# A change to a kernel

A Trainium2 kernel in raw Bass. Each change is traced through the code before it is run; then its result is given, and at the end why.

## The inputs

From the reference program:

~~~python
kernel_name = 'mk_macaron_d2_jaxref_r8_83d8ac'
~~~

The reference program's inputs, by name, type and shape:

~~~text
L0_attn_x: float32 [16, 512, 128]
L0_attn_Wq: float32 [128, 128]
L0_attn_bq: float32 [128]
L0_attn_Wk: float32 [128, 128]
L0_attn_bk: float32 [128]
L0_attn_Wv: float32 [128, 128]
L0_attn_bv: float32 [128]
L0_attn_Wo: float32 [128, 128]
L0_attn_bo: float32 [128]
L0_ffn_router_w: float32 [128, 8]
L0_ffn_w1: float32 [8, 128, 256]
L0_ffn_w3: float32 [8, 128, 256]
L0_ffn_w2: float32 [8, 256, 128]
L1_attn_ln_w: float32 [128]
L1_attn_ln_b: float32 [128]
L1_attn_W_qkv: float32 [128, 384]
L1_attn_b_qkv: float32 [384]
L1_attn_W_proj: float32 [128, 128]
L1_attn_b_proj: float32 [128]
L1_ffn_Wg: float32 [128, 8]
L1_ffn_bg: float32 [8]
L1_ffn_W1: float32 [8, 128, 512]
L1_ffn_b1: float32 [8, 512]
L1_ffn_W2: float32 [8, 512, 128]
L1_ffn_b2: float32 [8, 128]
~~~

## The kernel

This version passes the check below. Parts that the changes do not touch are left out, as marked.

~~~python
from contextlib import ExitStack
import concourse.bass as bass
from concourse import mybir
ALU = mybir.AluOpType
ACT = mybir.ActivationFunctionType
F32 = mybir.dt.float32
F16 = mybir.dt.float16
BF16 = mybir.dt.bfloat16
AX = mybir.AxisListType.X
P = 128
D = 128
T = 512
NS = T // P
NH = 16
DH = D // NH
NG = 4
HG = NH // NG
ST = P // HG
MROW = 3 * DH
E = 8
WIN = 32
QB = P - WIN
NB = -(-T // QB)
HB = NB // 2
PADL = WIN
TP = NB * QB
TK = PADL + TP
WS = 64.0
LN_EPS = 1e-5
NEG = -1e30
SCALE = DH ** -0.5
SLOTS = 2
POS = 16
STAGES = 6
MAINS = STAGES * SLOTS
KIND = ["ffn0", "win", "ffn0", "ffn1", "full", "ffn1"]
CH = {"ffn0": 2, "ffn1": 4}
LEAD = {"ffn0": 3, "ffn1": 3}
LAG = {"ffn0": dict(act=0, pool=1, dve=1), "ffn1": dict(act=2, pool=2, dve=2)}
LATE = dict(stats=5, moments=6, norm=8, norm2=9, xT=9, xh=10, xl=11, router=11, logits=12, rank=13, tanh=13,
            weights=14, combine=15, proj0=12, bias0=13, strip0=13, proj1=14, bias1=15, strip1=15)
EARLY = dict(stats=3, moments=4, norm=6, norm2=7, xT=7, xh=8, xl=9, router=9, logits=10, rank=11, tanh=11,
             weights=12, combine=13, proj0=10, bias0=11, strip0=11, proj1=12, bias1=13, strip1=13)
FULL = dict(stats=3, moments=4, norm=5, norm2=6, xT=8, xh=9, xl=9, proj0=10, bias0=11, strip0=11, proj1=12,
            bias1=13, strip1=13)
def kind(n):
    return KIND[n // SLOTS]
def is_ffn(n):
    return kind(n).startswith("ffn")
def hook_of(n, pos, step):
    if n + 1 < MAINS and kind(n + 1) == "full":
        return pos == FULL.get(step)
    return pos == (EARLY if n < 1 or is_ffn(n - 1) else LATE)[step]
FF = [n for n in range(MAINS) if is_ffn(n)]
AT = [n for n in range(MAINS) if not is_ffn(n)]
CBASE = [sum(E * CH[kind(m)] for m in FF if m < n) for n in range(MAINS + 1)]
LNBASE = [sum(2 if kind(m) == "full" else 1 for m in range(n)) for n in range(MAINS + 1)]
C0 = E * CH["ffn0"]
TILES = {"win": NB // HB, "full": NS}
UNITS = {k: HG * t for k, t in TILES.items()}
UBASE = [sum(NG * UNITS[kind(m)] for m in AT if m < n) for n in range(MAINS + 1)]
LATER = 7
PER_GROUP = (POS - 3 - LATER) // (NG - 1)
LITTLE = 22
DVE_STEPS = 158
def build(nc, x, Wq, bq, Wk, bk, Wv, bv, Wo, bo, rw0, w1, w3, w2, lnw, lnb, Wqkv, bqkv, Wproj, bproj,
          Wg, bg, W1, b1, W2, b2, out):
    SEQS = x.shape[0]
    BODIES = SEQS // SLOTS
    F0, F1 = w1.shape[2], W1.shape[2]
    assert x.shape[1:] == (T, D) and F0 == CH["ffn0"] * P and F1 == CH["ffn1"] * P and SEQS % SLOTS == 0
    nc.disable_value_cache = True
    ctx = ExitStack()
    with ctx:
        def sb(name, shape, dt=F32):
            return ctx.enter_context(nc.sbuf_tensor(name, shape, dt))
        def sem(name):
            return ctx.enter_context(nc.semaphore(name))
# ... lines 79 to 90 left out
        lom = sb("lom", [P, 2])
        b1c = sb("b1c", [P, E * CH["ffn1"]])
        bvb = sb("bvb", [P, 2, D])
        bob = sb("bob", [P, 2, D])
# ... lines 95 to 124 left out
        hidden = sb("hidden", [P, 2, 4, T], F16)
        hi, lo = hidden[:, 0], hidden[:, 1]
        cbs = sb("cbs", [P, 2, T])
        yc = sb("yc", [P, 2, T])
# ... lines 129 to 141 left out
        gated, act = pT[:, 0:4], pT[:, 4:8]
        oT = sb("oT", [P, 2, TP])
        rec = sb("rec", [P, NS, HG])
        ao = sb("ao", [P, NS, NH, DH])
        aT = sb("aT", [P, 2, T], F16)
        small = zz
        smallT = xn[:, 0]
        rows = acc[0:1].rearrange("p a (b d) -> p (a b) d", d=D)
        qkrow = xn[0:1, 1]
        brow = hidden[0:1].rearrange("p a b c -> p (a b c)").bitcast(F32).rearrange(
            "p (l k n) -> p l k n", l=2, k=2)
        stage = pT[:].rearrange("p (a b) c -> p a (b c)", a=2)
        rstage = sb("rstage", [P, 2, E])
        b1st = sb("b1st", [E * CH["ffn1"], P])
        b2st = sb("b2st", [2 * E, D])
        lrow = sb("lrow", [1, 2, P])
        ones = sb("ones", [1, P])
        U = ctx.enter_context(nc.psum_tensor("U", [P, 4, T], F32))
        Y = ctx.enter_context(nc.psum_tensor("Y", [P, 2, T], F32))
        T0 = ctx.enter_context(nc.psum_tensor("T0", [P, T], F32))
        T1 = ctx.enter_context(nc.psum_tensor("T1", [P, T], F32))
        T0h = T0[:].bitcast(F16)
        T1h = T1[:].bitcast(F16)
        per_body, loop_sems = {}, []
        def signal(name, times):
            s = sem(name)
            per_body[s.name] = times
            loop_sems.append(s)
            return s
        NFF, NAT = len(FF), len(AT)
        s_xin = [sem("xin_loaded0"), sem("xin_loaded1")]
        s_out = sem("out_stored")
        s_var = signal("variance_ready", LNBASE[MAINS])
        s_rstd = signal("rstd_ready", LNBASE[MAINS])
        s_xn = signal("norm_ready", MAINS)
        s_n2 = signal("second_norm_ready", SLOTS)
        s_rb = signal("residual_biased", NAT)
        s_xt = signal("normT_in_psum", MAINS)
        s_xh = signal("normT_hi_ready", MAINS)
        s_xl = signal("normT_lo_ready", MAINS)
        s_lg = signal("logits_in_psum", NFF)
        s_ls = signal("logits_shifted", NFF)
        s_ex = signal("router_exp_ready", NFF)
        s_c2 = signal("combine_ready", NFF)
        s_cp = signal("combineT_in_psum", NFF)
        s_ct = signal("combineT_ready", NFF)
        s_up = signal("up_in_psum", CBASE[MAINS])
        s_gt = signal("gate_in_psum", NFF // 2 * C0)
        s_si = signal("silu_ready", NFF // 2 * C0)
        s_pr = signal("gated_ready", NFF // 2 * C0)
        s_hi = signal("gated_hi_ready", NFF // 2 * C0)
        s_hf = signal("hidden_ready", NFF // 2 * E * CH["ffn1"])
        s_lo = signal("hidden_lo_ready", CBASE[MAINS])
        s_dn = signal("down_done", CBASE[MAINS])
        s_cb = signal("combine_bcast_in_psum", NFF * E)
        s_cs = signal("combine_bcast_ready", NFF * E)
        s_yc = signal("weighted_ready", NFF * E)
        s_ac = signal("accumulated", NFF * E)
        s_b2 = signal("bias2_in_psum", NFF // 2)
        s_b2c = signal("bias2_ready", NFF // 2)
        s_fin = signal("result_in_psum", MAINS)
        s_x = signal("residual_done", MAINS)
        s_pj = signal("proj_in_psum", NAT * 2 * NG)
        s_pb = signal("proj_biased", NAT * 2 * NG)
        s_qs = signal("q_strips_ready", NAT * NG)
        s_kt = signal("k_strips_unmasked", NAT * NG)
        s_k0 = signal("first_k_masked", NAT)
        s_kz = signal("k_masked", NAT * (NG - 1))
        s_vp = signal("v_in_psum", NAT)
        s_v = signal("v_ready", NAT)
        s_sa = signal("scores_for_max", UBASE[MAINS])
        s_mx = signal("max_taken", UBASE[MAINS])
        s_mp = signal("neg_max_ready", NAT * NG)
        s_mt = signal("neg_maxT_in_psum", NAT * NG)
        s_qm = signal("q_with_max_ready", NAT * NG)
        s_sc = signal("scores_in_psum", UBASE[MAINS])
        s_pe = signal("probs_ready", UBASE[MAINS])
        s_pv = signal("probs_used", UBASE[MAINS] // HG)
        s_o = signal("attn_outT_ready", NAT * NG)
        s_ot = signal("attn_out_in_psum", NAT * NG)
        s_ao = signal("attn_out_normed", NAT * NG)
        s_at = signal("attnT_in_psum", NAT)
        s_ah = signal("attnT_hi_ready", NAT)
        s_al = signal("attnT_lo_ready", NAT)
        s_dve = signal("vector_step", DVE_STEPS)
        s_gp = signal("gpsimd_step", 2 * SLOTS)
        s_ld = sem("weights_loaded")
        s_big = [sem("stage_loaded0"), sem("stage_loaded1")]
        s_su = sem("setup_vector_step")
        s_sg = sem("setup_gpsimd_step")
        s_sp = sem("setup_product_in_psum")
        s_go = sem("setup_done")
        s_rows = sem("setup_rows_identities_ready")
        s_hs = sem("setup_hi_ready")
        s_los = sem("setup_lo_ready")
        def count(it, s, n):
            return it * per_body[s.name] + max(n, 0) + 1
        def chunk(n, q):
            return CBASE[n] + q
        def fi(n):
            return FF.index(n)
        def ai(n):
            return AT.index(n)
        def glu(n, q):
            return fi(n) * C0 + q
        def plain(n, q):
            return (fi(n) - NFF // 2) * E * CH["ffn1"] + q
        def unit(n, g, u):
            return UBASE[n] + g * UNITS[kind(n)] + u
        def tile(n, g, t):
            return UBASE[n] // HG + g * TILES[kind(n)] + t
        def ends(n, q):
            per = E * CH[kind(n)] // POS
            return q // per if q % per == per - 1 else None
        def follows(n):
            return 0 < n < MAINS and is_ffn(n - 1) and is_ffn(n)
        def behind(n, q, engine):
            k = q - LAG[kind(n)][engine]
            return ends(n, k) if 0 <= k < E * CH[kind(n)] else None
        def expert_at(n, q, lag):
            C = CH[kind(n)]
            return (q - lag) // C if 0 <= q - lag < E * C and (q - lag) % C == C - 1 else None
        def within(n, g, u):
            nu = UNITS[kind(n)]
            if g == NG - 1:
                return {nu * (k + 1) // 8 - 1: POS - LATER + k for k in range(LATER)}.get(u)
            return {nu // 4: 3 + PER_GROUP * g, nu * 3 // 4 - 1: 4 + PER_GROUP * g}.get(u)
        def beside(n, u):
            first = [2, 3, "V", 4, 5, 6, 7]
            d = 2 if kind(n) == "full" else 1
            return ([first[u // d]] if u >= 0 and u % d == d - 1 and u // d < 7 else []) + \
                ([("hook", k) for k, at in ((0, d), (1, 5 * d)) if u == at])
        def bank(p):
            return T1[:] if p < 2 else U[:, 2 + p % 2]
        def xres(n):
            return xin[:, n % SLOTS] if n < SLOTS else xw[:, n % SLOTS]
        def flat(ap):
            return ap.rearrange("p a b -> p (a b)")
        def strip(j):
            return slice(ST * j, ST * (j + 1))
# ... lines 282 to 288 left out
        def row(v):
            return v.rearrange("(a n) -> a n", a=1)
        SETUP_DONE = 3
# ... lines 292 to 313 left out
            def load(it):
                for a in range(SLOTS):
                    sp.wait_ge(s_x, count(it, s_x, a + 1))
                    sp.dma_start(xin[:, a], xv[bass.ds((it + 1) * SLOTS + a, 1)].rearrange(
                        "o p s d -> p (o s) d")).then_inc(s_xin[a], 16)
            def store(it):
                for a in range(SLOTS):
                    sp.wait_ge(s_x, count(it, s_x, MAINS - SLOTS + a + 1))
                    sp.dma_start(ov[bass.ds(it * SLOTS + a, 1)].rearrange("o p s d -> p (o s) d"),
                                 xw[:, a]).then_inc(s_out, 16)
# ... lines 324 to 329 left out
        def _(pe):
            mm = nc.tensor.matmul
            def product(o, weights, moving, first=True, last=True, **kw):
                terms = [(0, 0), (1, 0), (0, 1)]
                for k, (i, j) in enumerate(terms):
                    ins = mm(o, weights(i), moving(j), start=first and k == 0, stop=last and k == 2, **kw)
                return ins
            def tokens(a, j):
                return xT[:, a, j, PADL:PADL + T]
            def turn(ps, src, width, ident_, at):
                return nc.tensor.transpose(ps[:, at:at + width], src, ident_)
# ... lines 341 to 353 left out
            ins.then_inc(s_sp, 1)
            nc.tensor.transpose(Y[:, 0, 0:E * CH["ffn1"]], b1st[:], ident[0:E * CH["ffn1"], 0:E * CH["ffn1"]])\
              .then_inc(s_sp, 1)
            pe.wait_ge(s_go, SETUP_DONE)
            def hook(it, n, pos):
                b, m = n - 1, n + 1
                if b >= 0 and is_ffn(b) and pos == 2:
                    pe.wait_ge(s_ac, count(it, s_ac, (fi(b) + 1) * E))
                    if n < MAINS and is_ffn(n):
                        pe.wait_ge(s_ct, count(it, s_ct, fi(n) + 1))
                    elif n < MAINS:
                        pe.wait_ge(s_pb, count(it, s_pb, ai(n) * 2 * NG + 2))
                    for s in range(NS):
                        ins = turn(T1, acc[:, b % 2, s * P:(s + 1) * P], P, ident[:], s * P)
                    ins.then_inc(s_fin, 1)
                if b >= 0 and not is_ffn(b):
                    i, l = ai(b), 0 if kind(b) == "win" else 1
                    if pos == 0:
                        pe.wait_ge(s_o, count(it, s_o, (i + 1) * NG))
                        if is_ffn(n):
                            pe.wait_ge(s_ct, count(it, s_ct, fi(n) + 1))
                        else:
                            pe.wait_ge(s_pb, count(it, s_pb, ai(n) * 2 * NG + 2))
                        for s in range(NS):
                            ins = turn(T1, oT[:, (NG - 1) % 2, s * P:(s + 1) * P], P, ident[:], s * P)
                        ins.then_inc(s_ot, 1)
                    if pos == 2:
                        pe.wait_ge(s_ao, count(it, s_ao, (i + 1) * NG))
                        for s in range(NS):
                            ins = turn(T1, flat(ao[:, s]), P, ident[:], s * P)
                        ins.then_inc(s_at, 1)
                    if pos == 4:
                        pe.wait_ge(s_al, count(it, s_al, i + 1))
                        for s in range(NS):
                            ins = product(T1[:, s * P:(s + 1) * P], lambda i_: aT[:, i_, s * P:(s + 1) * P],
                                          lambda j: wo[:, l, j])
                        ins.then_inc(s_fin, 1)
                if m >= MAINS:
                    return
                if hook_of(n, pos, "xT"):
                    pe.wait_ge(s_xn, count(it, s_xn, m + 1))
                    for s in range(NS):
                        ins = turn(T1, xn[:, m % 2, s], P, ident[:], s * P)
                    ins.then_inc(s_xt, 1)
                if hook_of(n, pos, "router") and is_ffn(m):
                    pe.wait_ge(s_xl, count(it, s_xl, m + 1))
                    r = 0 if kind(m) == "ffn0" else 1
                    for s in range(NS):
                        at = PADL + s * P
                        ins = product(T1[:, s * E:(s + 1) * E], lambda i: xT[:, m % 2, i, at:at + P],
                                      lambda j: wr[:, r, j])
                    ins.then_inc(s_lg, 1)
                if hook_of(n, pos, "proj0") and not is_ffn(m):
                    pe.wait_ge(s_xl, count(it, s_xl, m + 1))
                    project(m, 0).then_inc(s_pj, 1)
                if hook_of(n, pos, "proj1") and not is_ffn(m):
                    pe.wait_ge(s_pb, count(it, s_pb, ai(m) * 2 * NG + 1))
                    project(m, 1).then_inc(s_pj, 1)
            def project(n, p):
                l, c = 0 if kind(n) == "win" else 1, ((p % 2) * NG + p // 2) * P
                return product(bank(p), lambda i_: wqk[:, l, i_, c:c + P], lambda j: tokens(n % 2, j))
            def y_read(it, n):
                if n and is_ffn(n - 1):
                    pe.wait_ge(s_yc, count(it, s_yc, (fi(n - 1) + 1) * E))
                elif n:
                    pe.wait_ge(s_o, count(it, s_o, (ai(n - 1) + 1) * NG))
            def t0_read(it, n):
                if n and is_ffn(n - 1):
                    pe.wait_ge(s_cs, count(it, s_cs, (fi(n - 1) + 1) * E))
                elif n:
                    pe.wait_ge(s_qm, count(it, s_qm, (ai(n - 1) + 1) * NG))
                    pe.wait_ge(s_ao, count(it, s_ao, (ai(n - 1) + 1) * NG - 1))
            def ffn(it, n):
                a, k = n % 2, kind(n)
                C, L, nch = CH[k], LEAD[k], E * CH[k]
                V = W2s if k == "ffn1" else w2s
                def cols(w, q):
                    return lambda i: w[:, i, q * P:(q + 1) * P]
                def ahead(m, q):
                    b, j = m % 2, q % 2
                    if kind(m) == "ffn0":
                        if q >= 2 or follows(m):
                            pe.wait_ge(s_si, count(it, s_si, glu(m, q) - 1))
                        product(U[:, 2 * j], cols(w1s, q), lambda i: tokens(b, i)).then_inc(s_gt, 1)
                        if q >= 2 or follows(m):
                            pe.wait_ge(s_pr, count(it, s_pr, glu(m, q) - 1))
                        product(U[:, 2 * j + 1], cols(w3s, q), lambda i: tokens(b, i)).then_inc(s_up, 1)
                        return
                    if q >= 4 or follows(m) and kind(m - 1) == "ffn1":
                        pe.wait_ge(s_lo, count(it, s_lo, chunk(m, q) - 3))
                    elif follows(m):
                        pe.wait_ge(s_pr, count(it, s_pr, glu(m, 0) - 1 + q // 2))
                    product(U[:, q % 4], cols(W1s, q), lambda i: tokens(b, i)).then_inc(s_up, 1)
                def combine():
                    pe.wait_ge(s_c2, count(it, s_c2, fi(n) + 1))
                    for s in range(NS):
                        ins = nc.tensor.transpose(T1h[0:2 * E, s * P:(s + 1) * P], c2[:, s], ident16[:])
                    ins.then_inc(s_cp, 1)
                def broadcast(e):
                    if e:
                        pe.wait_ge(s_cs, count(it, s_cs, fi(n) * E + e))
                    elif k == "ffn1":
                        pe.wait_ge(s_b2c, count(it, s_b2c, fi(n) - NFF // 2 + 1))
                    else:
                        pe.wait_ge(s_ct, count(it, s_ct, fi(n) + 1))
                        t0_read(it, n)
                    mm(T0[:], sel[:, e], cT[:, a], start=True, stop=True).then_inc(s_cb, 1)
                if not follows(n):
                    pe.wait_ge(s_xl, count(it, s_xl, n + 1))
                    for q in range(L):
                        ahead(n, q)
                    combine()
                    y_read(it, n)
                for q in range(nch):
                    e = q // C
                    if q + L < nch:
                        ahead(n, q + L)
                    elif follows(n + 1):
                        if q + L == nch:
                            pe.wait_ge(s_xl, count(it, s_xl, n + 2))
                        ahead(n + 1, q + L - nch)
                    if q == 1 and follows(n):
                        combine()
                    if k == "ffn1" and q == 2:
                        pe.wait_ge(s_ct, count(it, s_ct, fi(n) + 1))
                        t0_read(it, n)
                        mm(T0[:], b2s[:, 0], cT[:, a], start=True, stop=False)
                        mm(T0[:], b2s[:, 1], cT[:, a], start=False, stop=True).then_inc(s_b2, 1)
                    if q % C == 0 and (e >= 2 or follows(n)):
                        pe.wait_ge(s_yc, count(it, s_yc, fi(n) * E + e - 1))
                    pe.wait_ge(s_lo, count(it, s_lo, chunk(n, q) + 1))
                    Q = chunk(n, q)
                    product(Y[:, e % 2], cols(V, q), lambda j: (lo if j else hi)[:, Q % 4],
                            first=q % C == 0, last=q % C == C - 1).then_inc(s_dn, 1)
                    if q % C == C - 1:
                        broadcast(e)
                    if ends(n, q) is not None:
                        hook(it, n, ends(n, q))
            def attention(it, n):
                a, k, i = n % 2, kind(n), ai(n)
                l = 0 if k == "win" else 1
                full = k == "full"
                nu = UNITS[k]
                def keep_v():
                    y_read(it, n)
                    for b in range(NS if full else NB):
                        at = PADL + b * P if full else b * QB
                        o = Y[:, 0, b * P:(b + 1) * P] if full else Y[:, b // HB, (b % HB) * P:(b % HB + 1) * P]
                        ins = product(o, lambda i_: xT[:, a, i_, at:at + P], lambda j: wv[:, l, j])
                    ins.then_inc(s_vp, 1)
                def for_max(g, u):
                    pe.wait_ge(s_qs, count(it, s_qs, i * NG + g + 1))
                    if g == 0:
                        pe.wait_ge(s_k0, count(it, s_k0, i + 1))
                    else:
                        pe.wait_ge(s_kz, count(it, s_kz, i * (NG - 1) + g))
                    pe.wait_ge(s_mx, count(it, s_mx, unit(n, g, u) - 1))
                    t, h = u // HG, g * HG + u % HG
                    if full:
                        ins = mm(U[:, u % 2], q3[:, g, t * P:(t + 1) * P], kz[:, h, PADL:PADL + T],
                                 start=True, stop=True)
                    else:
                        mm(U[0:QB, u % 2, 0:HB * P], identb[:, 0:QB], flat(maskq[:, t]), start=True, stop=False)
                        for b in range(HB):
                            at = (t * HB + b) * QB
                            ins = mm(U[0:QB, u % 2, b * P:(b + 1) * P], q3[:, g, at:at + QB], kz[:, h, at:at + P],
                                     start=False, stop=b == HB - 1)
                    ins.then_inc(s_sa, 1)
                def scores(g, u):
                    pe.wait_ge(s_qm, count(it, s_qm, i * NG + g + 1))
                    pe.wait_ge(s_pe, count(it, s_pe, unit(n, g, u) - 1))
                    t, h = u // HG, g * HG + u % HG
                    if full:
                        ks = PADL + t * P
                        ins = mm(U[:, 2 + u % 2], kz[:, h, ks:ks + P], q3m[:, g % 2, 0:T], start=True, stop=True)
                    else:
                        mm(U[:, 2 + u % 2, 0:HB * QB], identb[:], flat(maskk[:, t]), start=True, stop=False)
                        for b in range(HB):
                            at = (t * HB + b) * QB
                            ins = mm(U[:, 2 + u % 2, b * QB:(b + 1) * QB], kz[:, h, at:at + P],
                                     q3m[:, g % 2, at:at + QB], start=False, stop=b == HB - 1)
                    ins.then_inc(s_sc, 1)
                def values(g, t):
# ... lines 537 to 551 left out
                def turn_max(g):
                    if g == 0:
                        t0_read(it, n)
                    pe.wait_ge(s_mp, count(it, s_mp, i * NG + g + 1))
                    pe.wait_ge(s_ao, count(it, s_ao, i * NG + g - 1))
                    for b in range(NS if full else NB):
                        w = P if full else QB
                        ins = nc.tensor.transpose(T0h[:, b * w:(b + 1) * w], mp[0:w, g % 2, b], ident16[0:w, 0:w])
                    ins.then_inc(s_mt, 1)
                def turn_out(g):
                    pe.wait_ge(s_o, count(it, s_o, i * NG + g + 1))
                    pe.wait_ge(s_qm, count(it, s_qm, i * NG + min(g + 2, NG)))
                    pe.wait_ge(s_ao, count(it, s_ao, i * NG + g))
                    for s in range(NS):
                        ins = turn(T0, oT[:, g % 2, s * P:(s + 1) * P], P, ident[:], s * P)
                    ins.then_inc(s_ot, 1)
# ... lines 568 to 596 left out
                        turn_max(g + 1)
            with pe.Fori(0, BODIES) as it:
                for pos in range(POS):
                    hook(it, -1, pos)
                for n in range(MAINS):
                    (ffn if is_ffn(n) else attention)(it, n)
                hook(it, MAINS, 2)
                pe.wait_ge(s_x, count(it, s_x, MAINS))
        @block.scalar
        def _(eng):
            activate = nc.scalar.activation
            def copy(o, i, scale=1.0):
                return activate(o, i, ACT.Copy, scale=scale)
            for k, (_, dst, c) in enumerate(big):
                eng.wait_ge(s_big[k % 2], 16 * (k // 2 + 1))
                copy(dst[:, 0, c:c + E * F0], stage[:, k % 2], WS).then_inc(s_hs, 1)
            eng.sem_inc(s_go, 1)
            eng.wait_ge(s_go, SETUP_DONE)
            def hook(it, n, pos):
                b, m = n - 1, n + 1
                if b >= 0 and not is_ffn(b) and pos == 3:
                    eng.wait_ge(s_at, count(it, s_at, ai(b) + 1))
                    copy(aT[:, 0], T1[:]).then_inc(s_ah, 1)
                if m >= MAINS:
                    return
                if hook_of(n, pos, "xh"):
                    eng.wait_ge(s_xt, count(it, s_xt, m + 1))
                    copy(xT[:, m % 2, 0, PADL:PADL + T], T1[:]).then_inc(s_xh, 1)
                if hook_of(n, pos, "tanh") and is_ffn(m):
                    eng.wait_ge(s_ls, count(it, s_ls, fi(m) + 1))
                    activate(flat(ex[:]), flat(cw[:]), ACT.Tanh, scale=0.5).then_inc(s_ex, 1)
                for p in range(2):
                    if hook_of(n, pos, "bias%d" % p) and not is_ffn(m):
                        biased(it, m, p)
            def biased(it, n, p):
                i, l = ai(n), 0 if kind(n) == "win" else 1
                eng.wait_ge(s_pj, count(it, s_pj, i * 2 * NG + p + 1))
                if p % 2 == 0:
                    eng.wait_ge(s_qs, count(it, s_qs, i * NG + p // 2))
                else:
                    eng.wait_ge(s_kt, count(it, s_kt, i * NG + p // 2))
                c = (p % 2) * NG + p // 2
                bias = qkb[:, l, c:c + 1]
                activate(qk32[:, p % 2], bank(p), ACT.Identity, bias=bias, scale=1 / WS)
                activate(qk16[:, p % 2], bank(p), ACT.Identity, bias=bias, scale=1 / WS).then_inc(s_pb, 1)
            def ffn(it, n):
                k, i = kind(n), fi(n)
                C, L, nch = CH[k], LEAD[k], E * CH[k]
                def silu(m, q):
                    eng.wait_ge(s_gt, count(it, s_gt, glu(m, q) + 1))
                    eng.wait_ge(s_pr, count(it, s_pr, glu(m, q) - 3))
                    activate(act[:, q % 4], U[:, 2 * (q % 2)], ACT.Silu, scale=1 / WS).then_inc(s_si, 1)
                def spread(e):
                    eng.wait_ge(s_yc, count(it, s_yc, i * E + e - 1))
                    eng.wait_ge(s_cb, count(it, s_cb, i * E + e + 1))
                    copy(cbs[:, e % 2], T0[:]).then_inc(s_cs, 1)
                if k == "ffn0" and not follows(n):
                    for q in range(L):
                        silu(n, q)
                lag = LAG[k]["act"]
                for q in range(nch + max(lag, 1)):
                    Q = chunk(n, q)
                    if q < nch:
                        eng.wait_ge(s_dn, count(it, s_dn, Q - 3))
                        if k == "ffn0":
                            eng.wait_ge(s_pr, count(it, s_pr, glu(n, q) + 1))
                            copy(hi[:, Q % 4], gated[:, Q % 4]).then_inc(s_hi, 1)
                            if q + L < nch:
                                silu(n, q + L)
                            elif follows(n + 1) and kind(n + 1) == k:
                                silu(n + 1, q + L - nch)
                        else:
                            eng.wait_ge(s_up, count(it, s_up, Q + 1))
                            bias = b1c[:, q:q + 1]
                            activate(hi[:, Q % 4], U[:, q % 4], ACT.Gelu_apprx_tanh, bias=bias, scale=1 / WS)
                            activate(U[:, q % 4], U[:, q % 4], ACT.Gelu_apprx_tanh, bias=bias, scale=1 / WS)\
                                .then_inc(s_hf, 1)
                            if q == 2 + L:
                                eng.wait_ge(s_fin, count(it, s_fin, n - 1))
                                eng.wait_ge(s_b2, count(it, s_b2, i - NFF // 2 + 1))
                                copy(acc[:, n % 2], T0[:]).then_inc(s_b2c, 1)
                    if k == "ffn0" and expert_at(n, q, 1) is not None:
                        spread(expert_at(n, q, 1))
                    if behind(n, q, "act") is not None:
                        hook(it, n, behind(n, q, "act"))
            def attention(it, n):
                k, i = kind(n), ai(n)
                l = 0 if k == "win" else 1
                full = k == "full"
                nu = UNITS[k]
                w = T if full else HB * QB
                def out(g):
                    eng.wait_ge(s_pv, count(it, s_pv, tile(n, g, nu // HG)))
                    eng.wait_ge(s_ot, count(it, s_ot, i * NG + g - 1))
                    if full:
                        copy(oT[:, g % 2, 0:T], Y[:, g % 2]).then_inc(s_o, 1)
                    else:
                        copy(oT[:, g % 2].rearrange("p (a b) -> p a b", a=2), Y[:, :, 0:w]).then_inc(s_o, 1)
                for u in range(nu):
                    for what in beside(n, u):
                        if type(what) is tuple:
                            hook(it, n, what[1])
                        elif what != "V":
                            biased(it, n, what)
                hook(it, n, 2)
                for g in range(NG):
                    for u in range(nu):
                        t, j = u // HG, u % HG
                        eng.wait_ge(s_sc, count(it, s_sc, unit(n, g, u) + 1))
                        eng.wait_ge(s_pv, count(it, s_pv, tile(n, g, t) - 1))
                        activate(pT[:, tile(n, g, t) % 2 * HG + j, 0:w], U[:, 2 + u % 2, 0:w], ACT.Exp, scale=SCALE)\
                            .then_inc(s_pe, 1)
                        if u == 1 and g:
                            out(g - 1)
                        if within(n, g, u) is not None:
                            hook(it, n, within(n, g, u))
                out(NG - 1)
            with eng.Fori(0, BODIES) as it:
                for pos in range(POS):
                    hook(it, -1, pos)
                for n in range(MAINS):
                    (ffn if is_ffn(n) else attention)(it, n)
        @block.gpsimd
        def _(pool):
            g = nc.gpsimd
            done = [0]
            def step(ins):
                done[0] += 1
                ins.then_inc(s_sg, 1)
                pool.wait_ge(s_sg, done[0])
            for t in (ident, ident16, identb):
                step(g.memset(t[:], 0.0))
                step(g.affine_select(out=t[:], in_=t[:], compare_op=ALU.not_equal, fill=1.0, base=0,
                                     pattern=[[-1, P]], channel_multiplier=1))
            pool.sem_inc(s_rows, 1)
# ... lines 732 to 735 left out
            def keep(t, base, pattern, mult):
                step(g.affine_select(out=t, in_=t, compare_op=ALU.is_ge, fill=NEG, base=base, pattern=pattern,
                                     channel_multiplier=mult))
# ... lines 739 to 767 left out
            def tiles(ap):
                return ap.unsqueeze(1).broadcast_to([P, NS, D])
            def ordered(it, ins):
                steps[0] += 1
                ins.then_inc(s_gp, 1)
                pool.wait_ge(s_gp, count(it, s_gp, steps[0]))
            def hook(it, n, pos):
                m, b = n + 1, n - 1
                if pos == 3 and b >= 0 and not is_ffn(b):
                    res, full = xw[:, b % 2], kind(b) == "full"
                    pool.wait_ge(s_xn, count(it, s_xn, b + 1))
                    ins = g.tensor_tensor(res, res, tiles(bob[:, 1 if full else 0]), ALU.add)
                    if full:
                        ordered(it, ins)
                        ins = g.tensor_tensor(res, res, zz[:, b % 2], ALU.add)
                    ins.then_inc(s_rb, 1)
                if m >= MAINS:
                    return
                if hook_of(n, pos, "norm2") and kind(m) == "full":
                    pool.wait_ge(s_n2, count(it, s_n2, m % 2 + 1))
                    ordered(it, g.tensor_tensor(xn[:, m % 2], xn[:, m % 2], tiles(lnwb[:]), ALU.mult))
                    g.tensor_tensor(xn[:, m % 2], xn[:, m % 2], tiles(lnbb[:]), ALU.add).then_inc(s_xn, 1)
                if hook_of(n, pos, "moments"):
                    pool.wait_ge(s_var, count(it, s_var, LNBASE[m] + 1))
                    g.tensor_tensor(rstd[:], ve[:], mhalf[:], ALU.pow).then_inc(s_rstd, 1)
                if hook_of(n, pos, "norm") and kind(m) == "full":
                    pool.wait_ge(s_var, count(it, s_var, LNBASE[m] + 2))
                    g.tensor_tensor(rstd[:], ve[:], mhalf[:], ALU.pow).then_inc(s_rstd, 1)
            def accumulate(it, n, e):
                i = fi(n)
                if e == 0:
                    pool.wait_ge(s_fin, count(it, s_fin, n - 1))
                    if kind(n) == "ffn1":
                        pool.wait_ge(s_b2c, count(it, s_b2c, i - NFF // 2 + 1))
                pool.wait_ge(s_yc, count(it, s_yc, i * E + e + 1))
                if e == 0 and kind(n) == "ffn0":
                    g.tensor_tensor(acc[:, n % 2], zero[:], yc[:, e % 2], ALU.add).then_inc(s_ac, 1)
                else:
                    pool.wait_ge(s_ac, count(it, s_ac, i * E + e))
                    g.tensor_tensor(acc[:, n % 2], acc[:, n % 2], yc[:, e % 2], ALU.add).then_inc(s_ac, 1)
            def beside_chunk(it, n, q):
                if expert_at(n, q, LEAD["ffn0"] + 1) is not None:
                    accumulate(it, n, expert_at(n, q, LEAD["ffn0"] + 1))
                if behind(n, q, "pool") is not None:
                    hook(it, n, behind(n, q, "pool"))
            def ffn(it, n):
                nch, tail = E * CH["ffn0"], LEAD["ffn0"] + 1
                last = n - 1 if follows(n) and kind(n - 1) == "ffn0" else None
                if kind(n) == "ffn0":
                    for q in range(nch):
                        Q = chunk(n, q)
                        pool.wait_ge(s_hi, count(it, s_hi, glu(n, q) + 1))
                        g.tensor_tensor(lo[:, Q % 4], gated[:, Q % 4], hi[:, Q % 4], ALU.subtract).then_inc(s_lo, 1)
                        if last is not None and q < tail:
                            beside_chunk(it, last, nch + q)
                        beside_chunk(it, n, q)
                elif last is not None:
                    for q in range(tail):
                        beside_chunk(it, last, nch + q)
                if kind(n) == "ffn0":
                    if not follows(n + 1):
                        for q in range(tail):
                            beside_chunk(it, n, nch + q)
                else:
                    for pos in range(2):
# ... lines 833 to 837 left out
            def attention(it, n):
                i = ai(n)
                for grp in range(1, NG):
                    pool.wait_ge(s_kt, count(it, s_kt, i * NG + grp + 1))
                    for j in range(HG):
                        ins = g.tensor_tensor(kz[:, grp * HG + j, PADL:PADL + T], k3[:, grp % 2],
                                              smask[:, j:j + 1].broadcast_to([P, T]), ALU.mult)
                    ins.then_inc(s_kz, 1)
                for pos in range(POS):
                    hook(it, n, pos)
# ... lines 848 to 854 left out
        def _(v):
            vec = nc.vector
            done = [0]
            def link(ins):
                done[0] += 1
                ins.then_inc(s_su, 1)
                v.wait_ge(s_su, done[0])
            def split(dst_hi, dst_lo, src, scale=WS):
                link(vec.tensor_scalar(dst_hi, src, scale, None, ALU.mult))
                link(vec.scalar_tensor_tensor(dst_lo, src, scale, dst_hi, ALU.mult, ALU.subtract))
            link(vec.memset(wqk[:], 0.0))
            link(vec.memset(brow, 0.0))
# ... lines 867 to 901 left out
            link(vec.tensor_copy(lom[:], U[:, 3, 4 * NG:4 * NG + 2]))
            link(vec.tensor_copy(b1c[:], Y[:, 0, 0:E * CH["ffn1"]]))
            for k, (_, dst, c) in enumerate(big):
                v.wait_ge(s_hs, k + 1)
                vec.scalar_tensor_tensor(dst[:, 1, c:c + E * F0], stage[:, k % 2], WS, dst[:, 0, c:c + E * F0],
                                         ALU.mult, ALU.subtract).then_inc(s_los, 1)
            v.wait_ge(s_los, len(big))
            v.sem_inc(s_go, 1)
            v.wait_ge(s_go, SETUP_DONE)
            steps = [0]
            def bcast(ap, n_, axis=2):
                shape = list(ap.shape)
                return ap.unsqueeze(axis).broadcast_to(shape[:axis] + [n_] + shape[axis:])
            def normed(it, ps, g):
                o = ps[:].rearrange("p (s j r) -> p s j r", j=HG, r=ST)
                steps[0] += 1
                vec.reciprocal(rec[:], o[:, :, :, DH]).then_inc(s_dve, 1)
                v.wait_ge(s_dve, count(it, s_dve, steps[0]))
                vec.tensor_tensor(ao[:, :, g * HG:(g + 1) * HG], o[:, :, :, 0:DH], bcast(rec[:], DH, 3),
                                  ALU.mult).then_inc(s_ao, 1)
            def hook(it, n, pos):
                m = n + 1
                def step(ins):
                    steps[0] += 1
                    ins.then_inc(s_dve, 1)
                    v.wait_ge(s_dve, count(it, s_dve, steps[0]))
                def statistics(src, tiles):
                    for s in tiles:
                        ins = vec.bn_stats(st6[:, s], src[:, s])
                    return ins
                def moments():
                    vec.memset(ve[:], 0.0)
                    for s in range(NS):
                        ins = vec.bn_aggr(mv[:, s], st6[:, s])
                    step(ins)
                    vec.tensor_scalar(ve[:], mv[:, :, 1], LN_EPS, None, ALU.add).then_inc(s_var, 1)
                def normalise(dst, src):
                    for s in range(NS):
                        ins = vec.tensor_scalar(dst[:, s], src[:, s], mv[:, s, 0:1], rstd[:, s:s + 1],
                                                ALU.subtract, ALU.mult)
                    return ins
                b = n - 1
# ... lines 944 to 949 left out
                if b >= 0 and not is_ffn(b):
# ... lines 951 to 954 left out
                    if pos == 3:
                        v.wait_ge(s_ah, count(it, s_ah, i + 1))
                        vec.tensor_tensor(aT[:, 1], T1[:], aT[:, 0], ALU.subtract).then_inc(s_al, 1)
                    if pos == 5:
                        v.wait_ge(s_rb, count(it, s_rb, i + 1))
# ... lines 960 to 985 left out
                if hook_of(n, pos, "xl"):
                    v.wait_ge(s_xh, count(it, s_xh, m + 1))
                    vec.tensor_tensor(xT[:, a, 1, PADL:PADL + T], T1[:], xT[:, a, 0, PADL:PADL + T],
                                      ALU.subtract).then_inc(s_xl, 1)
                if not is_ffn(m):
                    for p in range(2):
# ... lines 992 to 994 left out
                if hook_of(n, pos, "logits"):
                    v.wait_ge(s_lg, count(it, s_lg, fi(m) + 1))
                    logits = T1[:, 0:NS * E].rearrange("p (s e) -> p s e", e=E)
                    if kind(m) == "ffn0":
                        step(vec.tensor_scalar(lg[:], logits, 1 / WS, None, ALU.mult))
                    else:
                        step(vec.scalar_tensor_tensor(lg[:], logits, 1 / WS, bcast(bgb[:], NS, 1), ALU.mult,
                                                      ALU.add))
                    step(vec.tensor_reduce(mx[:], lg[:], AX, ALU.max))
                    vec.tensor_tensor(cw[:], lg[:], bcast(mx[:], E), ALU.subtract).then_inc(s_ls, 1)
                if hook_of(n, pos, "rank"):
                    other, own = bcast(lg[:], E, 2), bcast(lg[:], E, 3)
# ... lines 1007 to 1010 left out
                    vec.tensor_reduce(rank[:], gt[:], AX, ALU.add)
                if hook_of(n, pos, "weights"):
                    v.wait_ge(s_ex, count(it, s_ex, fi(m) + 1))
                    step(vec.tensor_scalar(cw[:], ex[:], -1.0, 1.0, ALU.mult, ALU.add))
                    step(vec.reciprocal(cw[:], cw[:]))
                    step(vec.scalar_tensor_tensor(flat(ex[:]), flat(ex[:]), 1.0, flat(cw[:]), ALU.add, ALU.mult))
                    step(vec.scalar_tensor_tensor(flat(cw[:]), flat(rank[:]), 1.5, flat(ex[:]), ALU.is_lt, ALU.mult))
                    step(vec.tensor_reduce(ssum[:], cw[:], AX, ALU.add))
                if hook_of(n, pos, "combine"):
                    if kind(m) == "ffn1":
                        step(vec.tensor_reduce(zs[:], ex[:], AX, ALU.add))
                        step(vec.scalar_tensor_tensor(ssum[:], zs[:], 1e-8, ssum[:], ALU.mult, ALU.add))
                    step(vec.reciprocal(ssum[:], ssum[:]))
                    step(vec.tensor_tensor(cw[:], cw[:], bcast(ssum[:], E), ALU.mult))
                    step(vec.tensor_copy(c2[:, :, 0:E], cw[:]))
                    vec.tensor_tensor(c2[:, :, E:2 * E], cw[:], c2[:, :, 0:E], ALU.subtract).then_inc(s_c2, 1)
            def strips(it, n, p):
                i, g = ai(n), p // 2
                hi_, exact, mask = qk16[:, p % 2], qk32[:, p % 2], lom[:, p % 2:p % 2 + 1]
                v.wait_ge(s_pb, count(it, s_pb, i * 2 * NG + p + 1))
                if p % 2 == 0:
                    vec.scalar_tensor_tensor(q3[:, g, 0:T], hi_, mask, exact, ALU.mult, ALU.add).then_inc(s_qs, 1)
                    return
                v.wait_ge(s_kz, count(it, s_kz, i * (NG - 1) + max(g - 2, 0)))
                vec.scalar_tensor_tensor(k3[:, g % 2], hi_, mask, exact, ALU.mult, ALU.add).then_inc(s_kt, 1)
                if g == 0:
                    v.wait_ge(s_kt, count(it, s_kt, i * NG + 1))
                    for j in range(HG):
                        ins = vec.tensor_scalar(kz[:, j, PADL:PADL + T], k3[:, 0], smask[:, j:j + 1], None, ALU.mult)
                    ins.then_inc(s_k0, 1)
            def beside_chunk(it, n, q):
                k, i = kind(n), fi(n)
                if k == "ffn1" and expert_at(n, q, LAG[k]["dve"]) is not None:
                    e = expert_at(n, q, LAG[k]["dve"])
                    v.wait_ge(s_cb, count(it, s_cb, i * E + e + 1))
                    vec.tensor_copy(cbs[:, e % 2], T0[:]).then_inc(s_cs, 1)
                if expert_at(n, q, LEAD[k] + 1) is not None:
                    e = expert_at(n, q, LEAD[k] + 1)
                    v.wait_ge(s_dn, count(it, s_dn, chunk(n, (e + 1) * CH[k])))
                    v.wait_ge(s_cs, count(it, s_cs, i * E + e + 1))
                    v.wait_ge(s_ac, count(it, s_ac, i * E + e - 1))
                    vec.tensor_tensor(yc[:, e % 2], Y[:, e % 2], cbs[:, e % 2], ALU.mult).then_inc(s_yc, 1)
                if behind(n, q, "dve") is not None:
                    hook(it, n, behind(n, q, "dve"))
            def ffn(it, n):
                k, i = kind(n), fi(n)
                L, nch = LEAD[k], E * CH[k]
                for q in range(nch):
                    Q = chunk(n, q)
                    if k == "ffn0":
                        v.wait_ge(s_si, count(it, s_si, glu(n, q) + 1))
                        v.wait_ge(s_up, count(it, s_up, Q + 1))
                        v.wait_ge(s_lo, count(it, s_lo, Q - 3))
                        vec.scalar_tensor_tensor(gated[:, Q % 4], U[:, 2 * (q % 2) + 1], 1 / WS, act[:, q % 4],
                                                 ALU.mult, ALU.mult).then_inc(s_pr, 1)
                    else:
                        v.wait_ge(s_hf, count(it, s_hf, plain(n, q) + 1))
                        vec.tensor_tensor(lo[:, Q % 4], U[:, q % 4], hi[:, Q % 4], ALU.subtract).then_inc(s_lo, 1)
                    if follows(n) and q <= L:
                        beside_chunk(it, n - 1, E * CH[kind(n - 1)] + q)
                    if q == (2 if follows(n) else 1):
                        v.wait_ge(s_cp, count(it, s_cp, i + 1))
                        vec.tensor_copy(cT[:, n % 2], T1h[0:2 * E, 0:T]).then_inc(s_ct, 1)
                    beside_chunk(it, n, q)
                if not follows(n + 1):
                    for q in range(L + 1):
                        beside_chunk(it, n, nch + q)
            def attention(it, n):
                k, i = kind(n), ai(n)
                l = 0 if k == "win" else 1
                full = k == "full"
                nu = UNITS[k]
                nb, w, width = (NS, P, T) if full else (NB, QB, TP)
                def values_kept():
                    v.wait_ge(s_vp, count(it, s_vp, i + 1))
                    for b in range(nb):
                        src = Y[:, 0, b * P:(b + 1) * P] if full else Y[:, b // HB, (b % HB) * P:(b % HB + 1) * P]
                        ins = vec.scalar_tensor_tensor(v4[:, b, :, 0:DH], src.rearrange("p (h d) -> p h d", d=DH),
                                                       1 / WS, bvb[:, l].rearrange("p (h d) -> p h d", d=DH),
                                                       ALU.mult, ALU.add)
                    ins.then_inc(s_v, 1)
                def maxima(g, u):
                    v.wait_ge(s_sa, count(it, s_sa, unit(n, g, u) + 1))
                    t, j = u // HG, u % HG
                    if full:
                        vec.tensor_reduce(mxs[:, g % 2, j, t:t + 1], U[:, u % 2], AX, ALU.max).then_inc(s_mx, 1)
                    else:
                        vec.tensor_reduce(mxs[0:QB, g % 2, j, t * HB:(t + 1) * HB],
                                          U[0:QB, u % 2, 0:HB * P].rearrange("p (b k) -> p b k", k=P), AX,
                                          ALU.max).then_inc(s_mx, 1)
                def negate(g):
                    v.wait_ge(s_mx, count(it, s_mx, unit(n, g, nu)))
                    dst = mp[0:w, g % 2, 0:nb].rearrange("p b (j r) -> p b j r", r=ST)[:, :, :, MROW]
                    vec.tensor_scalar(dst, mxs[0:w, g % 2, :, 0:nb].rearrange("p j b -> p b j"), -1.0, None,
                                      ALU.mult).then_inc(s_mp, 1)
                def with_max(g):
                    v.wait_ge(s_mt, count(it, s_mt, i * NG + g + 1))
                    vec.tensor_tensor(q3m[:, g % 2, 0:width], T0h[:, 0:width], q3[:, g, 0:width], ALU.add)\
                        .then_inc(s_qm, 1)
                for u in range(nu + 2):
                    if u < nu:
                        maxima(0, u)
                    for what in beside(n, u - 2):
                        if what == "V":
                            values_kept()
                        elif type(what) is tuple:
                            hook(it, n, what[1])
                        else:
                            strips(it, n, what)
                negate(0)
                with_max(0)
                hook(it, n, 2)
                for g in range(NG):
                    for u in range(nu):
                        if g + 1 < NG:
                            maxima(g + 1, u)
                        if within(n, g, u) is not None:
                            hook(it, n, within(n, g, u))
                    if g:
                        v.wait_ge(s_ot, count(it, s_ot, i * NG + g))
                        normed(it, T0, g - 1)
                    if g + 1 < NG:
                        negate(g + 1)
                        with_max(g + 1)
# ... lines 1135 to 1141 left out
_INS = ['L0_attn_x', 'L0_attn_Wq', 'L0_attn_bq', 'L0_attn_Wk', 'L0_attn_bk', 'L0_attn_Wv', 'L0_attn_bv',
# ... lines 1143 to 1145 left out
def kernel(**inputs):
# ... lines 1147 to 1152 left out
    for name in _INS:
        a = _np.ascontiguousarray(inputs[name])
        arrays[f"in_{name}_dram"] = a
        args.append(nc.dram_tensor(f"in_{name}_dram", a.shape, _mybir.dt.from_np(a.dtype), kind="ExternalInput").ap())
    shape = arrays["in_L0_attn_x_dram"].shape
    args.append(nc.dram_tensor("out_0_dram", shape, _mybir.dt.float32, kind="ExternalOutput").ap())
# ... lines 1159 to 1162 left out
~~~

## The check

Each version is built for the chip and then run in the instruction-level simulator with its race detector on. The run must end, and the outputs must be finite and agree with the reference within bounds. A version can fail by a data race, a semaphore race, a deadlock, NaN or inf, wrong values, a read of memory that it has not written, or a refusal by the build. The simulator fills memory that was never written with NaN and refuses most reads of bytes that still belong to an earlier tile.

## Change 1, to the kernel above

~~~diff
--- before.py
+++ after.py
@@ -646,7 +646,7 @@
                     eng.wait_ge(s_gt, count(it, s_gt, glu(m, q) + 1))
                     eng.wait_ge(s_pr, count(it, s_pr, glu(m, q) - 3))
                     activate(act[:, q % 4], U[:, 2 * (q % 2)], ACT.Silu, scale=1 / WS).then_inc(s_si, 1)
-                def spread(e):
+                def spread(i, e):
                     eng.wait_ge(s_yc, count(it, s_yc, i * E + e - 1))
                     eng.wait_ge(s_cb, count(it, s_cb, i * E + e + 1))
                     copy(cbs[:, e % 2], T0[:]).then_inc(s_cs, 1)
@@ -654,7 +654,7 @@
                     for q in range(L):
                         silu(n, q)
                 lag = LAG[k]["act"]
-                for q in range(nch + max(lag, 1)):
+                for q in range(nch + max(lag, 0 if follows(n + 1) else 1)):
                     Q = chunk(n, q)
                     if q < nch:
                         eng.wait_ge(s_dn, count(it, s_dn, Q - 3))
@@ -676,7 +676,9 @@
                                 eng.wait_ge(s_b2, count(it, s_b2, i - NFF // 2 + 1))
                                 copy(acc[:, n % 2], T0[:]).then_inc(s_b2c, 1)
                     if k == "ffn0" and expert_at(n, q, 1) is not None:
-                        spread(expert_at(n, q, 1))
+                        spread(i, expert_at(n, q, 1))
+                    if q == 0 and follows(n) and kind(n - 1) == "ffn0":
+                        spread(i - 1, E - 1)
                     if behind(n, q, "act") is not None:
                         hook(it, n, behind(n, q, "act"))
             def attention(it, n):
~~~

### Trace

1. The diff, in order.
 - `spread(e)` becomes `spread(i, e)`. It touches `cbs[:, e % 2]`, bank T0, and s_yc, s_cb, s_cs.
 - The scalar trip count becomes `nch + max(lag, 0 if follows(n + 1) else 1)`.
 - The in-body call passes `i`. A new call `spread(i - 1, E - 1)` runs at q=0 when `follows(n) and kind(n - 1) == "ffn0"`.

2. Layers. Main blocks 0,1 and 4,5 are ffn0, 6,7 and 10,11 are ffn1, and 2,3 and 8,9 are attention. `follows` holds for 1,5,6,7,11. `fi` of 0,1,4,5,6,7,10,11 is 0..7. The argument of `count` is used as a number of increments: n=0 gives a threshold of 1, so a starting offset of 1 is implied. Its setting is not printed, but the change leaves it alone.

3. Is any spread lost or doubled? ffn0 has nch=16, C=2 and lag 0. `expert_at(n, q, 1)` gives e=0 at q=2, e=6 at q=14 and e=7 at q=16. Blocks 0, 4 and 5 now make 16 trips and lose e=7. Blocks 1, 5 and 6 issue it at q=0 with i-1 = 0, 2, 3, which are `fi` of 0, 4, 5. Block 1 has `follows(2)` false, so it keeps 17 trips. Blocks 7 and 11 follow ffn1 and add nothing. The total is unchanged, as is the order of e.

4. Does the removed trip carry anything else? At q=16, `q < nch` is false and `behind` sees k=16, outside the range. Only the spread was there. ffn1 keeps nch+2 trips because its lag is 2.

5. Can block 1 deadlock, since scalar now does hi(1,0) and `silu(1,3)` before the spread? hi waits for 13 s_dn and 17 s_pr. gated(1,0) is DVE's first act in block 1. It needs silu(1,0), issued at block 0 q=13, and the up product from PE's `ahead(1,0)`, also at q=13. Nothing there needs the eighth s_cs.

6. `silu(1,3)` waits for 20 s_gt. PE makes that product at block 1 q=0, after block 0's `broadcast(7)`, which waits for s_cs 7 only (spread 6, scalar q=14). `ahead(1,3)` needs 18 s_si, from silus already issued. Its s_gt increment precedes its wait for 18 s_pr. So scalar reaches spread(0,7), which waits for 6 s_yc (DVE, block 0 q=15) and 8 s_cb (`broadcast(7)`). No cycle.

7. Who needs s_cs 8? DVE's yc(7) needs it at block 1 q=3, since 19-4=15. It comes after gated(1,3), whose silu precedes the spread. PE's first need is `t0_read` in `broadcast(0)` after q=1; its q=0 wait is 7 s_yc, supplied by DVE at q=1 using s_cs 7. Pool q=0 needs only hi(1,0). Blocks 4 to 5 repeat these counts. DVE runs block 4's LATE combine at block 5 q=0, and PE's `combine()` at q=1 asks for no spread.

8. Block 6 is ffn1. At q=0 scalar waits for 61 s_dn and 65 s_up. `ahead(6,0)` ran on PE at block 5 q=13 after 63 s_pr. The two Gelu activations follow, then spread(3,7), which waits for 30 s_yc and 32 s_cb, both from block 5's work. PE's q=0 wait for 31 s_yc is met by DVE at q=1, which needs hf(6,1), which scalar makes after the spread. The spread needs none of these, so no cycle.

9. Could T0 be overwritten before the late read? Block 1's `broadcast(0)` waits on `t0_read`, s_cs 8. Block 6's b2s product at q=2 waits for s_cs 32. Both close it by completion.

10. Could `cbs` be overwritten? spread(0,7) writes `cbs[:,1]` after 6 s_yc, so yc(5) has read it. Block 1's spread(1,0) waits for 7 s_yc, so yc(6) has read `cbs[:,0]`. In block 6 DVE also increments s_cs. Its first copy is at q=5, after its own q=3 wait for s_cs 32, so increments from two engines cannot satisfy each other's threshold.

11. Did the earlier spread shield the instructions now ahead of it? The hi write is covered by s_dn, `act[:,3]` by 16 s_pr, and the U in-place write by s_up, behind PE's s_pr wait. The Trainium skill's PSUM page makes two engines on one bank and quadrant an error: silu and Gelu use U, spread uses T0, separate tensors under the waits above. The spread is still a ScalarE copy from PSUM to SBUF, legal on that page.

12. Every moved wait is met by work independent of it. The riskiest access is the late T0 read, closed by `pe.wait_ge(s_cs, count(it, s_cs, (fi(n - 1) + 1) * E))`. The forecast is a pass.

Verdict before the run: it passes the check (chance of passing: 93 in 100).

### Result

The version failed with a semaphore race.

~~~text
SemaphoreRace: DVE (I-23537) increments semaphore 123:hidden_lo_ready from 65 to 66 and is not ordered after PE (I-5344)'s wait for it >= 64, which can be met by Pool (I-19694) (incremented it to 64) and also by this update: on hardware the wait may pass after either.
~~~

## Trying a fix

Counts start at 1, so 64 is the 63rd increment: Pool's lo(5,14), awaited by PE at block 5, q=14. Pool's lo(5,15) makes 65; 65 to 66 is DVE's lo(6,0). DVE waits only for hf(6,0), whose scalar waits are 61 `s_dn` and 65 `s_up`; `ahead(6,0)` precedes PE's wait. Formerly scalar's spread(5,7) came first and awaited `broadcast(7)`, hence PE's last `s_lo` waits. The shortened trip count with the call at q=0 moved it behind hf(6,0). DVE's first increment must follow all 64 Pool increments. Waiting on DVE supplies that and leaves scalar's new order alone. Blocks 5 to 6 are the only changed handover of `s_lo`; `s_cs` is guarded by DVE's wait for 32.

~~~diff
--- before.py
+++ after.py
@@ -1068,4 +1068,6 @@
                     else:
                         v.wait_ge(s_hf, count(it, s_hf, plain(n, q) + 1))
+                        if q == 0 and follows(n) and kind(n - 1) == "ffn0":
+                            v.wait_ge(s_lo, count(it, s_lo, Q))
                         vec.tensor_tensor(lo[:, Q % 4], U[:, q % 4], hi[:, Q % 4], ALU.subtract).then_inc(s_lo, 1)
                     if follows(n) and q <= L:
~~~

At block 6, Q is 64, so DVE's increment follows every increment counted by PE's waits for 63 and 64. Pool's lo(5,15) needs hi(5,15) and gated(5,15), both issued before block 6, and 60 `s_dn`, so no cycle appears. The left-out lines might hold another ordering that the early spread supplied, chiefly around T0 or the normalisation hooks. The printed waits cover their visible uses, so a pass is likely. Chance of passing: 88 in 100.

The patched version passed the check.

The pass confirms that ordering `lo[:, 0]` of block 6 after Pool's 64 increments removes the race, with no deadlock from the added wait; the patched version was not run on a chip. It cures the fault and keeps scalar's new order. Following Pool's 64 increments was one way: an order behind PE's last `s_lo` wait of block 5 would also have served. It gives up one overlap: DVE's first subtraction of block 6 can no longer run beside Pool's last one of block 5. No other printed handover needs mending.

## Why change 1 failed

The deciding rule is that an increment which a wait for at least a count did not count, and which could stand in for one that it counted, is safe only behind that wait, or behind the increments that it counted. Before the change the scalar engine's `s_cb` wait carried the first kind of order to DVE; the added `s_lo` wait gives the second. A chip could be harmed too: with Pool at 62 increments, DVE's would release PE, which reads `lo[:, 2]` before Pool writes it (not run).

The trace in hindsight. Step 11 asked the right question, "Did the earlier spread shield the instructions now ahead of it?", but tested only their memory: the `hi` write, `act[:,3]`, U and T0. It did not follow Gelu(6,0) on through `s_hf` to the DVE instruction whose `.then_inc(s_lo, 1)` shares a semaphore with Pool.

Step 10 ran the two-engine test for `s_cs` alone. Step 8 listed the very waits that remain and used them only to rule out a cycle.

Two printed lines show it: Pool's `lo[:, Q % 4], gated[:, Q % 4], hi[:, Q % 4], ALU.subtract).then_inc(s_lo, 1)` and DVE's `lo[:, Q % 4], U[:, q % 4], hi[:, Q % 4], ALU.subtract).then_inc(s_lo, 1)`. Setting the second against PE's waits at block 5, q=14 and q=15 exposes the missing link. Step 12 therefore looked for the main risk in the wrong place, the T0 read.

To carry over. When a wait moves behind other work on an engine, list every semaphore that work leads to, downstream engines included. For any that two engines increment, find what still orders the second engine's first increment after the waits on the first engine's last ones, or after the increments that those waits count.
